# A change to a kernel

A Trainium2 kernel in Tile for eight cores. Each change is traced through the code before it is run; then its result is given, and at the end why.

## The inputs

From the reference program:

~~~python
kernel_name = 'mk_xattn_ffn_d1_seqx_r8_dc7007'
~~~

The reference program's inputs, by name, type and shape, before any split over the cores:

~~~text
x: bfloat16 [32, 64, 256]
ctx_2048: bfloat16 [32, 64, 256]
L0_xattn_Wq: bfloat16 [64, 64]
L0_xattn_bq: bfloat16 [64]
L0_xattn_Wk: bfloat16 [64, 64]
L0_xattn_bk: bfloat16 [64]
L0_xattn_Wv: bfloat16 [64, 64]
L0_xattn_bv: bfloat16 [64]
L0_xattn_Wo: bfloat16 [64, 64]
L0_xattn_bo: bfloat16 [64]
L0_ffn_w1: bfloat16 [704, 256]
L0_ffn_w2: bfloat16 [256, 704]
L0_ffn_w3: bfloat16 [704, 256]
~~~

## The kernel

This version passes the check below.

~~~python
import math
import ml_dtypes
import numpy as np
import concourse.bass as bass
import concourse.tile as tile
from concourse import mybir
F32 = mybir.dt.float32
BF16 = mybir.dt.bfloat16
F16 = mybir.dt.float16
ALU = mybir.AluOpType
ACTF = mybir.ActivationFunctionType
AX = mybir.AxisListType
NH, KC, T, C = 8, 8, 256, 64
HID = 704
HS = HID // 8
EPS = 1e-5
def input_shard_spec():
    ax = ("core_a", "core_b", "hbm")
    return {
        "x": (ax, None, None),
        "ctx_2048": (ax, None, None),
        "L0_ffn_w1": (ax, None),
        "L0_ffn_w3": (ax, None),
        "L0_ffn_w2": (None, ax),
    }
def _consts():
    inv = 1.0 / (10000.0 ** (np.arange(0, KC, 2, dtype=np.float32) / KC))
    ang = np.arange(T, dtype=np.float32)[None, :] * inv[:, None]
    cos, sin = np.cos(ang), np.sin(ang)
    r = np.arange(128) % 32
    f = r % 4
    qt = np.where((r < 16)[:, None], cos[f], sin[f])
    kt = np.where(((r // 8) % 2 == 0)[:, None], cos[f], sin[f])
    tabs = np.concatenate([qt, kt], axis=1).astype(np.float16)
    sel = np.zeros((2, 64, 256), np.float32)
    for h in range(NH):
        for rr in range(32):
            col = h * 32 + rr
            j = rr % 8
            for which in range(2):
                plain = (rr < 16) if which == 0 else ((rr // 8) % 2 == 0)
                if plain:
                    sel[which, h * 8 + j, col] = 1.0
                elif j < 4:
                    sel[which, h * 8 + j + 4, col] = -1.0
                else:
                    sel[which, h * 8 + j - 4, col] = 1.0
    pack = np.zeros((128, 1024), np.uint16)
    pack[0:64, 0:256] = sel[0].astype(ml_dtypes.bfloat16).view(np.uint16)
    pack[64:128, 0:256] = sel[1].astype(ml_dtypes.bfloat16).view(np.uint16)
    pack[:, 256:768] = tabs.view(np.uint16)
    pack[:, 768:896] = np.eye(128, dtype=np.float32).astype(ml_dtypes.bfloat16).view(np.uint16)
    pack[:, 896:1024] = np.eye(128, dtype=np.float16).view(np.uint16)
    return pack.view(ml_dtypes.bfloat16)
def kernel(tc, ins, outs):
    nc = tc.nc
    out = outs[0]
    pack_d = nc.inline_tensor(_consts(), "const_pack")
    ET = mybir.EngineType
    with (
        tc.sbuf_pool(name="cst", bufs=1) as cst,
        tc.sbuf_pool(name="wk", bufs=2) as wk,
        tc.sbuf_pool(name="pp", bufs=6) as ppool,
        tc.psum_pool(name="ps", bufs=1) as ps,
        tc.psum_pool(name="pj", bufs=2) as pjp,
        tc.psum_pool(name="pso", bufs=1) as pso,
        tc.psum_pool(name="pss", bufs=2) as pss,
    ):
        xs = cst.tile([128, 2, T], BF16, name="xs")
        cs = cst.tile([128, 2, T], BF16, name="cs")
        pack = cst.tile([128, 1024], BF16, name="pack")
        wqk = cst.tile([128, 64], BF16, name="wqk")
        wvo = cst.tile([64, 2, 64], BF16, name="wvo")
        bqk = cst.tile([128, 1], BF16, name="bqk")
        bvo = cst.tile([128, 2], BF16, name="bvo")
        w13 = cst.tile([HS, 2, 256], BF16, name="w13")
        w2s = cst.tile([128, 2, HS], BF16, name="w2s")
        wmine = cst.tile([128, 608], BF16, name="wmine")
        wall = cst.tile([128, 8, 608], BF16, name="wall")
        wsum = cst.tile([128, 4], F32, name="wsum")
        wsums = cst.tile([128, 8, 4], F32, name="wsums")
        every = [cst.tile([128, 8, T], BF16, name=f"every{p}") for p in range(2)]
        mine = [cst.tile([128, T], BF16, name=f"mine{p}") for p in range(2)]
        cc_ctx = tc.collective(
            replica_groups=[list(range(8))],
            shared_outs=[wsums[:], wall[:], every[0][:], every[1][:]],
            sems=4,
        )
        def col(n):
            return ins[f"L0_xattn_{n}"][:].rearrange("(a b) -> a b", b=1)
        sel = pack[:, 0:256]
        tabs = pack[:, 256:768].bitcast(F16).rearrange("q (a t) -> q a t", a=2)
        idb = pack[:, 768:896]
        idh = pack[:, 896:1024].bitcast(F16)
        mhalf = cst.tile([128, 1], F32, name="mhalf")
        phalf = cst.tile([128, 1], F32, name="phalf")
        ones = cst.tile([128, 128], F32, name="ones")
        scr = cst.tile([128, 1], F32, name="scr")
        wrm = cst.tile([128, 512], BF16, name="wrm")
        v9 = [cst.tile([128, 2, NH, 9], BF16, name=f"v9_{b}") for b in range(4)]
        woT = cst.tile([128, 128], F16, name="woT")
        poall = pso.tile([128, 2, 2, NH, 9], F32, name="poall")
        wqs = cst.tile([128, 256], F16, name="wqs")
        wks = cst.tile([128, 256], BF16, name="wks")
        wvT = cst.tile([128, 64], BF16, name="wvT")
        bias = cst.tile([128, 4], F32, name="bias")
        bo2 = cst.tile([128, 1], F32, name="bo2")
        wm = cst.tile([128, 3], F32, name="wm")
        wsc = cst.tile([128, 3], F32, name="wsc")
        xn = [cst.tile([128, T], F16, name=f"xn{p}") for p in range(2)]
        on = [cst.tile([128, 2, 128], F16, name=f"on{p}") for p in range(2)]
        S2 = (EPS / 127.0) ** 2
        def loads():
            nc.sync.dma_start(out=xs[:], in_=ins["x"].rearrange("(p a) c t -> (a c) p t", a=2))
            nc.scalar.dma_start(out=pack[:, 0:768], in_=pack_d[:, 0:768])
            nc.sync.dma_start(out=wqk[0:64, :], in_=ins["L0_xattn_Wq"][:, :])
            nc.sync.dma_start(out=cs[:], in_=ins["ctx_2048"].rearrange("(p a) c t -> (a c) p t", a=2))
            nc.sync.dma_start(out=bqk[0:64, :], in_=col("bq"))
            nc.sync.dma_start(out=w13[:, 0, :], in_=ins["L0_ffn_w1"][:, :])
            nc.sync.dma_start(out=w13[:, 1, :], in_=ins["L0_ffn_w3"][:, :])
            nc.sync.dma_start(out=w2s[:], in_=ins["L0_ffn_w2"].rearrange("(k q) h -> q k h", q=128))
            nc.sync.dma_start(out=pack[:, 768:1024], in_=pack_d[:, 768:1024])
            nc.sync.dma_start(out=wvo[:, 0, :], in_=ins["L0_xattn_Wv"][:, :])
            nc.sync.dma_start(out=wvo[:, 1, :], in_=ins["L0_xattn_Wo"][:, :])
            nc.gpsimd.dma_start(out=wqk[64:128, :], in_=ins["L0_xattn_Wk"][:, :])
            nc.gpsimd.dma_start(out=bqk[64:128, :], in_=col("bk"))
        def loads2():
            for i, n in enumerate(("bv", "bo")):
                for d in range(2):
                    nc.gpsimd.dma_start(out=bvo[d * 64 : d * 64 + 64, i : i + 1], in_=col(n))
        def fills():
            nc.vector.memset(wrm[:], 0.0)
            nc.vector.memset(mhalf[:], -0.5)
            nc.vector.memset(phalf[:], 0.5)
            nc.scalar.activation(out=scr[:], in_=mhalf[:], func=ACTF.Exp)
            nc.vector.memset(ones[:], 1.0)
            nc.vector.memset(wsum[:], 0.0)
            for b in range(4):
                nc.vector.memset(v9[b][:], 1.0)
            nc.vector.memset(wmine[:], 0.0)
            nc.vector.memset(woT[:], 0.0)
        def ln_stats(src, nm):
            st = wk.tile([128, 6], F32, name="st" + nm)
            mv = wk.tile([128, 2], F32, name="mv" + nm)
            nc.vector.bn_stats(out=st[:], in_=src)
            nc.vector.bn_aggr(out=mv[:], in_=st[:])
            return mv
        def ln1_a(p):
            mv = ln_stats(xs[:, p, :], "1")
            ve = wk.tile([128, 1], F32, name="ve1")
            rs = wk.tile([128, 1], F32, name="rs1")
            nc.vector.tensor_scalar(out=ve[:], in0=mv[:, 1:2], scalar1=EPS, scalar2=None, op0=ALU.add)
            nc.gpsimd.tensor_tensor(out=rs[:], in0=ve[:], in1=mhalf[:], op=ALU.pow)
            return mv, rs
        def ln1_b(p, mv, rs, eng):
            eng.tensor_scalar(out=xn[p][:], in0=xs[:, p, :], scalar1=mv[:, 0:1], scalar2=rs[:], op0=ALU.subtract, op1=ALU.mult)
        def warm(dst, n):
            for _ in range(n):
                nc.tensor.matmul(dst, lhsT=wrm[:, 0:128], rhs=wrm[:, 0 : dst.shape[-1]], start=True, stop=True)
        def prep_w(which):
            w = slice(which * 64, which * 64 + 64)
            pq = pjp.tile([128, 256], F32, name="pq", tag="j")
            for d in range(2):
                nc.tensor.matmul(pq[d * 64 : d * 64 + 64, :], lhsT=wqk[w, :], rhs=sel[w, :], start=True, stop=True)
            nc.scalar.activation(out=(wks if which else wqs)[:], in_=pq[:], func=ACTF.Copy)
        def prep_b():
            pb = [ps.tile([128, 2], F32, name="pb0", tag="m")[:], poall[:, 0, 0, 0, 0:2]]
            for which in range(2):
                w = slice(which * 64, which * 64 + 64)
                for j in range(2):
                    nc.tensor.matmul(pb[which][:, j : 1 + j], lhsT=sel[w, j * 128 : j * 128 + 128], rhs=bqk[w, :], start=True, stop=True)
                nc.vector.tensor_copy(out=bias[:, which * 2 : which * 2 + 2], in_=pb[which])
        def prep_vo():
            pvo = ps.tile([128, 512], F32, name="pvo", tag="m")
            for d in range(2):
                nc.tensor.matmul(pvo[d * 64 : d * 64 + 64, 0:64], lhsT=wvo[:, 0, :], rhs=idb[0:64, 0:64], start=True, stop=True)
                nc.tensor.matmul(pvo[d * 64 : d * 64 + 64, 64:128], lhsT=wvo[:, 1, :], rhs=idb[0:64, 0:64], start=True, stop=True)
            nc.vector.tensor_copy(out=wvT[:], in_=pvo[:, 0:64])
            for d in range(2):
                s = slice(d * 64, d * 64 + 64)
                nc.vector.tensor_copy(out=woT[s, s], in_=pvo[s, 64:128])
        def prep_bo():
            pbo = ps.tile([128, 512], F32, name="pbo", tag="m")
            nc.tensor.matmul(pbo[:, 0:1], lhsT=woT[:], rhs=bvo[:, 0:1], start=True, stop=True)
            nc.vector.tensor_tensor(out=bo2[:], in0=pbo[:, 0:1], in1=bvo[:, 1:2], op=ALU.add)
        strips = [[[cst.tile([128, 2, T], F16, name=f"st{p}{w}{j}") for j in range(2)] for w in range(2)] for p in range(2)]
        def rope_mm(b, which, j):
            p, a = b // 2, b % 2
            s = slice(a * 64, a * 64 + 64)
            pj = pjp.tile([128, T], F32, name="pj", tag="j")
            src = cs[s, p, :] if which else xn[p][s, :]
            nc.tensor.matmul(pj[:], lhsT=(wks if which else wqs)[s, j * 128 : j * 128 + 128], rhs=src, start=True, stop=True)
            def finish():
                nc.vector.scalar_tensor_tensor(
                    out=strips[p][which][j][:, a], in0=pj[:], scalar=bias[:, which * 2 + j : which * 2 + j + 1],
                    in1=tabs[:, which, :], op0=ALU.add, op1=ALU.mult,
                )
            return finish
        def rope(b, which, j):
            rope_mm(b, which, j)()
        def rope2(p, which, j):
            fs = [rope_mm(2 * p + a, which, j) for a in range(2)]
            for f in fs:
                f()
        def vproj(b):
            p, a = b // 2, b % 2
            s = slice(a * 64, a * 64 + 64)
            pv = ps.tile([128, 2, 64], F32, name="pv", tag="m")
            for st in range(2):
                nc.tensor.matmul(pv[:, st, :], lhsT=cs[s, p, st * 128 : st * 128 + 128], rhs=wvT[s, :], start=True, stop=True)
            nc.vector.tensor_copy(
                out=v9[b][:, :, :, 0:8].rearrange("q a h c -> q (a h) c"),
                in_=pv[:].rearrange("q a (h c) -> q (a h) c", c=8),
            )
        pS, pe = {}, {}
        def scores(e):
            b, hp = e // 4, e % 4
            pS[e] = pss.tile([128, 2, 2, T], F32, name="pS", tag="s")
            for st in range(2):
                for hh in range(2):
                    h = hp * 2 + hh
                    j, r = h // 4, slice((h % 4) * 32, (h % 4) * 32 + 32)
                    nc.tensor.matmul(
                        pS[e][:, hh, st, :], lhsT=strips[b // 2][1][j][r, b % 2, st * 128 : st * 128 + 128],
                        rhs=strips[b // 2][0][j][r, b % 2, :], start=True, stop=True, tile_position=((h % 4) * 32, 0),
                    )
        def expo(e):
            pe[e] = ppool.tile([128, 2, 2, T], BF16, name="pe")
            nc.scalar.activation(out=pe[e][:], in_=pS[e][:], func=ACTF.Exp, scale=1.0 / math.sqrt(KC))
        def pv_mm(e):
            b, hp = e // 4, e % 4
            for hh in range(2):
                h = hp * 2 + hh
                for tt in range(2):
                    for st in range(2):
                        nc.tensor.matmul(
                            poall[:, b % 2, tt, h, :], lhsT=pe[e][:, hh, st, tt * 128 : tt * 128 + 128],
                            rhs=v9[b][:, st, h, :], start=st == 0, stop=st == 1,
                        )
        def normalise(b):
            p, a = b // 2, b % 2
            po = poall[:, a]
            rd = wk.tile([128, 16], F32, name="rd")
            nc.vector.reciprocal(out=rd[:], in_=po.rearrange("q a h c -> q (a h) c")[:, :, 8])
            for tt in range(2):
                nc.vector.tensor_tensor(
                    out=on[p][:, tt, a * 64 : a * 64 + 64].rearrange("q (h c) -> q h c", c=8),
                    in0=po[:, tt, :, 0:8],
                    in1=rd[:, tt * 8 : tt * 8 + 8].unsqueeze(2).broadcast_to([128, 8, 8]), op=ALU.mult,
                )
        def absmax(dst, src):
            nc.vector.tensor_reduce(out=dst, in_=src, axis=AX.X, op=ALU.max, apply_absolute_value=True)
        class Ffn:
            def __init__(f, p, aux):
                f.p, f.aux = p, aux
                def t(n, w, dt=F32, np_=128):
                    return cst.tile([np_, w], dt, name=f"{n}_{p}")
                f.oT = t("oT", T, F16)
                f.x1, f.xc, f.xq = t("x1", T), t("xc", T), t("xq", T, F16)
                f.ve, f.se, f.rse, f.am, f.ac, f.ra, f.isx = (t(n, 1) for n in ("ve", "se", "rse", "am", "ac", "ra", "isx"))
                f.c0, f.c1, f.rc, f.ec, f.t0, f.t1, f.rh, f.c2 = (t(n, 1) for n in ("c0", "c1", "rc", "ec", "t0", "t1", "rh", "c2"))
                f.xqT = cst.tile([128, 2, 128], BF16, name=f"xqT_{p}")
                f.g, f.mg = t("g", HID), t("mg", 2)
                f.th = [t(f"th{ch}", 352) for ch in range(2)]
                f.hq = t("hq", HID, F16)
                f.hqT = cst.tile([HS, 8, 128], BF16, name=f"hqT_{p}")
                f.p13, f.pth = {}, {}
            def o_tr(f, pool, tag):
                f.pt = pool.tile([128, 2, 128], F16, name="ptO", tag=tag)
                for tt in range(2):
                    nc.tensor.transpose(f.pt[:, tt, :], on[f.p][:, tt, :], idh)
            def o_evac(f, act):
                src = f.pt[:].rearrange("q a b -> q (a b)")
                if act:
                    nc.scalar.activation(out=f.oT[:], in_=src, func=ACTF.Copy)
                else:
                    nc.vector.tensor_copy(out=f.oT[:], in_=src)
            def proj(f):
                f.px = pjp.tile([128, T], F32, name="px", tag="j")
                nc.tensor.matmul(f.px[:], lhsT=woT[:], rhs=f.oT[:], start=True, stop=True)
            def norm_a(f):
                nc.vector.scalar_tensor_tensor(out=f.x1[:], in0=f.px[:], scalar=bo2[:], in1=xs[:, f.p, :], op0=ALU.add, op1=ALU.add)
                mv = ln_stats(f.x1[:], "2")
                nc.vector.tensor_scalar(out=f.ve[:], in0=mv[:, 1:2], scalar1=EPS, scalar2=S2, op0=ALU.add, op1=ALU.mult)
                nc.gpsimd.tensor_tensor(out=f.se[:], in0=f.ve[:], in1=phalf[:], op=ALU.pow)
                f.aux.tensor_scalar(out=f.xc[:], in0=f.x1[:], scalar1=mv[:, 0:1], scalar2=None, op0=ALU.subtract)
            def norm_b(f):
                absmax(f.am[:], f.xc[:])
                nc.vector.tensor_scalar(out=f.ac[:], in0=f.am[:], scalar1=1.0 / 127.0, scalar2=f.se[:], op0=ALU.mult, op1=ALU.max)
                nc.vector.reciprocal(out=f.ra[:], in_=f.ac[:])
                f.aux.tensor_scalar(out=f.xq[:], in0=f.xc[:], scalar1=f.ra[:], scalar2=1536.0, op0=ALU.mult, op1=ALU.add)
                nc.vector.reciprocal(out=f.rse[:], in_=f.se[:])
                nc.gpsimd.tensor_scalar(out=f.isx[:], in0=f.ac[:], scalar1=f.rse[:], scalar2=EPS / 127.0, op0=ALU.mult, op1=ALU.mult)
                nc.gpsimd.tensor_tensor(out=f.c0[:], in0=f.isx[:], in1=wm[:, 0:1], op=ALU.mult)
                nc.gpsimd.tensor_tensor(out=f.c1[:], in0=f.isx[:], in1=wm[:, 1:2], op=ALU.mult)
            def x_tr(f):
                f.ptx = ps.tile([128, 2, 128], F16, name="ptx", tag="m")
                for dk in range(2):
                    nc.tensor.transpose(f.ptx[:, dk, :], f.xq[:, dk * 128 : dk * 128 + 128], idh)
            def x_evac(f):
                nc.vector.tensor_scalar(out=f.xqT[:], in0=f.ptx[:], scalar1=-1536.0, scalar2=None, op0=ALU.add)
            def bounds(f):
                nc.vector.reciprocal(out=f.rc[:], in_=f.c1[:])
                nc.gpsimd.tensor_scalar(out=f.ec[:], in0=f.rc[:], scalar1=EPS / 127.0, scalar2=None, op0=ALU.mult)
            def mm1(f, ch, which):
                if ch not in f.p13:
                    f.p13[ch] = pss.tile([128, 2, 512], F32, name=f"p13_{ch}", tag="s")
                for dk in range(2):
                    o = which * 176 + dk * 88
                    nc.tensor.matmul(
                        f.p13[ch][:, which, 0:352], lhsT=f.xqT[:, dk, :], rhs=wall[:, ch * 4 : ch * 4 + 4, o : o + 88],
                        start=dk == 0, stop=dk == 1,
                    )
            def silu(f, ch):
                nc.scalar.activation(out=f.th[ch][:], in_=f.p13[ch][:, 0, 0:352], func=ACTF.Silu, scale=f.c0[:])
            def gate(f, ch):
                nc.vector.tensor_tensor(out=f.g[:, ch * 352 : ch * 352 + 352], in0=f.th[ch][:], in1=f.p13[ch][:, 1, 0:352], op=ALU.mult)
            def gmax(f, ch):
                absmax(f.mg[:, ch : ch + 1], f.g[:, ch * 352 : ch * 352 + 352])
            def scale_a(f):
                nc.vector.tensor_scalar(out=f.t0[:], in0=f.mg[:, 0:1], scalar1=1.0 / 127.0, scalar2=f.ec[:], op0=ALU.mult, op1=ALU.max)
            def scale_b(f):
                nc.vector.tensor_scalar(out=f.t1[:], in0=f.mg[:, 1:2], scalar1=1.0 / 127.0, scalar2=f.t0[:], op0=ALU.mult, op1=ALU.max)
                nc.vector.reciprocal(out=f.rh[:], in_=f.t1[:])
            def hquant(f, ch, act):
                o = slice(ch * 352, ch * 352 + 352)
                if act:
                    nc.scalar.activation(out=f.hq[:, o], in_=f.g[:, o], func=ACTF.Copy, scale=f.rh[:], bias=1536.0)
                else:
                    nc.vector.tensor_scalar(out=f.hq[:, o], in0=f.g[:, o], scalar1=f.rh[:], scalar2=1536.0, op0=ALU.mult, op1=ALU.add)
            def c2s(f):
                nc.gpsimd.tensor_tensor(out=f.t0[:], in0=f.t1[:], in1=f.c1[:], op=ALU.mult)
                nc.gpsimd.tensor_tensor(out=f.c2[:], in0=f.t0[:], in1=wm[:, 2:3], op=ALU.mult)
            def h_tr(f, ch):
                f.pth[ch] = pjp.tile([HS, 4, 128], F16, name="pth", tag="j")
                for k in range(4):
                    kk = ch * 4 + k
                    nc.tensor.transpose(f.pth[ch][:, k, :], f.hq[:, kk * HS : kk * HS + HS], idh)
            def h_evac(f, ch, act):
                dst = f.hqT[:, ch * 4 : ch * 4 + 4, :]
                if act:
                    nc.scalar.activation(out=dst, in_=f.pth[ch][:], func=ACTF.Copy, bias=-1536.0)
                else:
                    nc.vector.tensor_scalar(out=dst, in0=f.pth[ch][:], scalar1=-1536.0, scalar2=None, op0=ALU.add)
            def mm2(f, ch):
                if ch == 0:
                    f.py = ps.tile([128, T], F32, name="py", tag="m")
                for k in range(ch * 4, ch * 4 + 4):
                    nc.tensor.matmul(f.py[:], lhsT=f.hqT[:, k, :], rhs=wall[0:HS, k, 352:608], start=k == 0, stop=k == 7)
            def out(f):
                nc.vector.scalar_tensor_tensor(out=mine[f.p][:], in0=f.py[:], scalar=f.c2[:], in1=f.x1[:], op0=ALU.mult, op1=ALU.add)
        def wsum_local(cc):
            junk = wk.tile([128, 256], BF16, name="junk")
            for i in range(2):
                nc.scalar.activation(out=junk[0:HS, :], in_=w13[:, i, :], func=ACTF.Abs, accum_out=wsum[0:HS, i : i + 1])
            nc.scalar.activation(out=junk[:, 0:176], in_=w2s[:].rearrange("q a b -> q (a b)"), func=ACTF.Abs, accum_out=wsum[:, 2:3])
            inc = cc.remote_dma_broadcast_einops(wsums[:], wsum[:], remote_sem=cc.sems[0], repeat="R p f -> S p R f")
            cc.wait_inc(cc.sems[0], inc, acquire=[wsums[:]])
        def wquant(cc):
            pw = ps.tile([128, 512], F32, name="pw", tag="m")
            nc.tensor.matmul(pw[:, 0:32], lhsT=ones[:], rhs=wsums[:].rearrange("q r f -> q (r f)"), start=True, stop=True)
            wt = wk.tile([128, 3], F32, name="wt")
            nc.vector.tensor_reduce(out=wt[:], in_=pw[:, 0:32].rearrange("q (r f) -> q f r", f=4)[:, 0:3, :], axis=AX.X, op=ALU.add)
            nc.vector.tensor_scalar(out=wm[:], in0=wt[:], scalar1=1.0 / (HID * 256), scalar2=EPS, op0=ALU.mult, op1=ALU.max)
            nc.vector.reciprocal(out=wsc[:], in_=wm[:])
            yield
            for i in range(2):
                nc.gpsimd.tensor_scalar(out=w13[:, i, :], in0=w13[:, i, :], scalar1=wsc[0:HS, i : i + 1], scalar2=192.0, op0=ALU.mult, op1=ALU.add)
            f2 = w2s[:].rearrange("q a b -> q (a b)")
            nc.gpsimd.tensor_scalar(out=f2, in0=f2, scalar1=wsc[:, 2:3], scalar2=192.0, op0=ALU.mult, op1=ALU.add)
            yield
            f13 = w13[:].rearrange("q a b -> q (a b)")
            nc.vector.tensor_scalar(out=f13, in0=f13, scalar1=193.0, scalar2=191.0, op0=ALU.min, op1=ALU.max)
            nc.vector.tensor_scalar(out=f2, in0=f2, scalar1=193.0, scalar2=191.0, op0=ALU.min, op1=ALU.max)
            yield
            pt = ps.tile([128, 1024], BF16, name="ptw", tag="m")
            for i in range(2):
                for dk in range(2):
                    o = i * 176 + dk * 88
                    nc.tensor.transpose(pt[:, o : o + 88], w13[:, i, dk * 128 : dk * 128 + 128], idb[0:HS, 0:HS])
            for dk in range(2):
                nc.tensor.transpose(pt[0:HS, 352 + dk * 128 : 352 + dk * 128 + 128], w2s[:, dk, :], idb)
            nc.vector.tensor_scalar(out=wmine[:, 0:352], in0=pt[:, 0:352], scalar1=-192.0, scalar2=None, op0=ALU.add)
            nc.vector.tensor_scalar(out=wmine[0:HS, 352:608], in0=pt[0:HS, 352:608], scalar1=-192.0, scalar2=None, op0=ALU.add)
            inc = cc.remote_dma_broadcast_einops(wall[:], wmine[:], remote_sem=cc.sems[1], repeat="R p f -> S p R f")
            cc.wait_inc(cc.sems[1], inc, acquire=[wall[:]])
            yield
        def gather(cc, p):
            inc = cc.remote_dma_broadcast_einops(every[p][:], mine[p][:], remote_sem=cc.sems[2 + p], repeat="R p f -> S p R f")
            cc.wait_inc(cc.sems[2 + p], inc, acquire=[every[p][:]])
            dst = out.rearrange("(r p a) c t -> p (a c) r t", p=2, a=2)
            nc.sync.dma_start(out=dst[p], in_=every[p][:])
        with cc_ctx as cc, tc.manual_schedule(engines={ET.PE, ET.Activation, ET.DVE, ET.Pool, ET.SP}):
            loads()
            fills()
            wd = pss.tile([128, 512], F32, name="pw0", tag="s")[:]
            wh = wd[:, 0:256]
            warm(wd, 6)
            st0 = ln1_a(0)
            loads2()
            prep_w(0)
            warm(wh, 2)
            prep_w(1)
            ln1_b(0, *st0, nc.vector)
            warm(wh, 1)
            prep_b()
            q0 = rope_mm(0, 0, 0)
            warm(wh, 1)
            k0 = rope_mm(0, 1, 0)
            q0()
            k0()
            warm(wd, 2)
            q1 = rope_mm(0, 0, 1)
            warm(wd, 1)
            scores(0)
            scores(1)
            k1 = rope_mm(0, 1, 1)
            q1()
            k1()
            wsum_local(cc)
            expo(0)
            expo(1)
            prep_vo()
            vproj(0)
            rope(1, 0, 0)
            rope(1, 1, 0)
            wq = wquant(cc)
            f0 = Ffn(0, nc.gpsimd)
            f1 = Ffn(1, nc.vector)
            def ln1():
                ln1_b(1, *ln1_a(1), nc.gpsimd)
            R = lambda *a: (lambda: rope(*a))
            R2 = lambda *a: (lambda: rope2(*a))
            WQ = lambda: next(wq)
            V = lambda b: (lambda: vproj(b))
            N = lambda b: (lambda: normalise(b))
            P = lambda e: (lambda: pv_mm(e))
            side = {
                0: [P(0), R(1, 0, 1), R(1, 1, 1)],
                1: [P(1), ln1, V(1)],
                2: [P(2), R2(1, 1, 0)],
                3: [P(3), WQ],
                4: [P(4), N(0), R2(1, 0, 0), WQ],
                5: [P(5), prep_bo, R2(1, 1, 1), WQ],
                6: [P(6), WQ, V(2)],
                7: [P(7), R2(1, 0, 1)],
                8: [P(8), N(1), V(3)],
                9: [P(9), lambda: f0.o_tr(ps, "m"), lambda: f0.o_evac(False)],
                10: [P(10), f0.proj],
                11: [P(11), f0.norm_a],
                12: [P(12), N(2), f0.norm_b],
                13: [P(13)],
                14: [P(14), f0.x_tr, f0.x_evac, f0.bounds, lambda: f0.mm1(0, 0), lambda: f0.mm1(0, 1)],
                15: [],
            }
            for e in range(16):
                if e + 2 < 16:
                    scores(e + 2)
                    expo(e + 2)
                for f in side[e]:
                    f()
            pv_mm(15)
            f0.mm1(1, 0)
            normalise(3)
            f1.o_tr(ps, "m")
            f0.mm1(1, 1)
            f1.o_evac(True)
            f1.proj()
            f0.silu(0)
            f0.silu(1)
            f1.norm_a()
            f0.gate(0)
            f1.norm_b()
            f1.x_tr()
            f0.gate(1)
            f1.x_evac()
            f0.gmax(0)
            f0.gmax(1)
            f1.mm1(0, 0)
            f1.mm1(0, 1)
            f1.mm1(1, 0)
            f1.mm1(1, 1)
            f0.scale_a()
            f0.scale_b()
            f1.silu(0)
            f0.hquant(0, False)
            f0.c2s()
            f0.h_tr(0)
            f1.bounds()
            f1.gate(0)
            f1.silu(1)
            f0.hquant(1, True)
            f0.h_tr(1)
            f1.gmax(0)
            f1.gate(1)
            f0.h_evac(0, True)
            f0.h_evac(1, True)
            f1.gmax(1)
            f1.scale_a()
            f1.scale_b()
            f0.mm2(0)
            f0.mm2(1)
            f1.hquant(0, False)
            f1.hquant(1, True)
            f1.c2s()
            f0.out()
            gather(cc, 0)
            f1.h_tr(0)
            f1.h_tr(1)
            f1.h_evac(0, False)
            f1.h_evac(1, True)
            f1.mm2(0)
            f1.mm2(1)
            f1.out()
            gather(cc, 1)
~~~

## The check

Each version is built for the chip and then run in the instruction-level simulator with its race detector on. The run must end, and the outputs must be finite and agree with the reference within bounds. A version can fail by a data race, a semaphore race, a deadlock, NaN or inf, wrong values, a read of memory that it has not written, or a refusal by the build. The simulator fills memory that was never written with NaN and refuses most reads of bytes that still belong to an earlier tile. Tile gives a tile its slot at its first write; tiles of one tag take their slots in the order in which the code first writes them, while other ready work may be reordered; a deadlock over slots is found when the kernel is built.

## Change 1, to the kernel above

~~~diff
--- before.py
+++ after.py
@@ -409,12 +409,11 @@
             k0 = rope_mm(0, 1, 0)
             q0()
             k0()
-            warm(wd, 2)
+            warm(wd, 1)
             q1 = rope_mm(0, 0, 1)
-            warm(wd, 1)
+            k1 = rope_mm(0, 1, 1)
             scores(0)
             scores(1)
-            k1 = rope_mm(0, 1, 1)
             q1()
             k1()
             wsum_local(cc)
@@ -436,22 +435,22 @@
             N = lambda b: (lambda: normalise(b))
             P = lambda e: (lambda: pv_mm(e))
             side = {
-                0: [P(0), R(1, 0, 1), R(1, 1, 1)],
-                1: [P(1), ln1, V(1)],
-                2: [P(2), R2(1, 1, 0)],
-                3: [P(3), WQ],
-                4: [P(4), N(0), R2(1, 0, 0), WQ],
-                5: [P(5), prep_bo, R2(1, 1, 1), WQ],
-                6: [P(6), WQ, V(2)],
-                7: [P(7), R2(1, 0, 1)],
-                8: [P(8), N(1), V(3)],
-                9: [P(9), lambda: f0.o_tr(ps, "m"), lambda: f0.o_evac(False)],
-                10: [P(10), f0.proj],
-                11: [P(11), f0.norm_a],
-                12: [P(12), N(2), f0.norm_b],
-                13: [P(13)],
-                14: [P(14), f0.x_tr, f0.x_evac, f0.bounds, lambda: f0.mm1(0, 0), lambda: f0.mm1(0, 1)],
-                15: [],
+                0: [],
+                1: [P(0), R(1, 0, 1), R(1, 1, 1)],
+                2: [P(1), ln1, V(1)],
+                3: [P(2), R2(1, 1, 0)],
+                4: [P(3), R2(1, 1, 1)],
+                5: [P(4), N(0), WQ],
+                6: [P(5), R2(1, 0, 0), WQ],
+                7: [P(6), R2(1, 0, 1), V(2)],
+                8: [P(7), WQ, prep_bo],
+                9: [P(8), N(1), lambda: f0.o_tr(ps, "m"), V(3)],
+                10: [P(9), lambda: f0.o_evac(False), f0.proj, WQ],
+                11: [P(10), f0.norm_a],
+                12: [P(11), f0.norm_b],
+                13: [P(12), N(2), f0.x_tr, f0.x_evac, f0.bounds],
+                14: [P(13)],
+                15: [P(14), lambda: f0.mm1(0, 0), lambda: f0.mm1(0, 1), lambda: P(15)()],
             }
             for e in range(16):
                 if e + 2 < 16:
@@ -459,17 +458,17 @@
                     expo(e + 2)
                 for f in side[e]:
                     f()
-            pv_mm(15)
+            nc.scalar.activation(out=scr[:], in_=mhalf[:], func=ACTF.Silu)
             f0.mm1(1, 0)
             normalise(3)
             f1.o_tr(ps, "m")
             f0.mm1(1, 1)
-            f1.o_evac(True)
+            f1.o_evac(False)
             f1.proj()
             f0.silu(0)
             f0.silu(1)
+            f0.gate(0)
             f1.norm_a()
-            f0.gate(0)
             f1.norm_b()
             f1.x_tr()
             f0.gate(1)
~~~

### Trace

1. Hunks in order.
 - Prologue: `warm(wd, 2)` becomes `warm(wd, 1)`, the later `warm(wd, 1)` goes, and `k1 = rope_mm(0, 1, 1)` moves before `scores(0)`. Touches tag "j" (2 slots) and tag "s" (2 slots).
 - `side` table: each `P(e)` runs one trip later. WQ stages move to trips 5, 6, 8, 10; `R2(1, 1, 1)` to 4; `R2(1, 0, 0)` to 6; `prep_bo` to 8; `o_tr` and `V(3)` to 9; `o_evac` and `proj` to 10; `N(2)`, `x_tr`, `x_evac` and `bounds` to 13. Touches tag "m" (1 slot), tag "j", `poall`, `strips`, and the `pp` pool (6 slots).
 - Tail: `pv_mm(15)` moves into trip 15, a Silu on `scr` is added, `f1.o_evac(True)` becomes `False`, and `f0.gate(0)` precedes `f1.norm_a()`.

2. Prologue, tag "j". q0 and k0 hold the two slots and are read by `q0()` and `k0()`. Then q1 and k1 take the two slots, both written before `q1()` and `k1()`. Their predecessors' readers stand earlier in DVE order, so each slot is freed. `scores(0)` reads `strips[0][*][0]`, written by `q0()` and `k0()`. Tag "s": `wd` has its last write before `scores(0)`, so `scores(0)` and `scores(1)` find the second slot and then wd's. Nothing blocks here.

3. Do the delayed exponentials overrun `pp`? Trip e writes `pe[e+2]` and then reads `pe[e-1]`. At trip 4, `pe[6]` is the seventh tile and needs the slot of `pe[0]`, read by P(0) in trip 1. The live tiles are at most `pe[e-1]..pe[e+2]`, four out of six. At trip 15, P(14) and P(15) both run. Fine.

4. `poall` halves. P(3) is in trip 4 and N(0) in trip 5. P(8), the first to overwrite half 0, is in trip 9. P(7) is in trip 8, N(1) in 9, and P(12) in 13. P(11) is in 12 and N(2) in 13. P(15) precedes `normalise(3)`. Every accumulation pair is completed by adjacent matmuls, so the bank-wide clear of has_written bits that the Trainium skill's PSUM page describes hits no open group. Data order holds.

5. `v9`: V(1) in trip 2 precedes P(4) in 5, V(2) in 7 precedes P(8) in 9, and V(3) in 9 precedes P(12) in 13. `wall`: the fourth WQ in trip 10 precedes `mm1` in 15. `bo2`: `prep_bo` in 8 precedes `norm_a` in 11. `wm`: WQ in 5 precedes `norm_b` in 12. All are written before use.

6. Are the `strips` written before `scores` reads them? The loop runs `scores(e + 2)` before `side[e]`.
 - `scores(4)`, trip 2: `strips[0]`, j=0, a=1, from the prologue's `rope(1, 0, 0)` and `rope(1, 1, 0)`.
 - `scores(6)`, trip 4: j=1, a=1, from trip 1.
 - `scores(8)`, trip 6: b=2, hp=0, h=0 and 1, so j=0. It reads `lhsT=strips[1][1][0]`, written by `R2(1, 1, 0)` in trip 3, and `rhs=strips[1][0][0][r, 0, :]`. The only writer of the latter is `R2(1, 0, 0)`, now in `side[6]`, which follows `scores(8)` in the same trip. The old table had it in trip 4.
 - `scores(10)`, trip 8: j=1, from trips 4 and 7. Good.
 So `scores(8)` reads bytes of `strips[1][0][0]` that no instruction has written. `scores(9)`, in trip 7, comes after the writer. The finding stands: a read of unwritten SBUF, visible when that matmul runs, unless something stops the kernel sooner.

7. Tag "m", one slot, trip by trip. Trip 2: pv for V(1), copied inside V(1). Trip 5: `pw`, reduced inside the same WQ. Trip 7: pv. Trip 8: the third WQ is only the clamp, and `prep_bo` uses and reads its tile. Trip 9: `f0.o_tr(ps, "m")` writes `ptO` on PE. Next is `V(3)`, whose `pv = ps.tile(... tag="m")` is first written by a PE matmul. Trip 10: `f0.o_evac(False)` reads `ptO` by `nc.vector.tensor_copy`.
 Does anything free `ptO` before V(3) needs its slot? Its only reader is that trip-10 copy. The pv matmul waits for the slot; V(3)'s own `nc.vector.tensor_copy` waits for the pv matmul; and `o_evac`'s copy stands behind V(3)'s copy on DVE.

8. Could reordering let `o_evac` go first? The block is under `tc.manual_schedule(engines={ET.PE, ET.Activation, ET.DVE, ET.Pool, ET.SP})`, which names DVE and PE, so the hand-written order is taken as the order on both. The cycle is then PE pv matmul → release of `ptO` → DVE `o_evac` copy → DVE V(3) copy → PE pv matmul. The old table had V(3) in trip 8 and `o_tr` directly followed by `o_evac` in trip 9, so it had no such cycle. This is a slot deadlock, found while the build allocates slots.

9. Remaining "m" use: trip 10 `ptw` comes after `o_evac`. Trip 13 `ptx` is written and read in that trip. Tail: `f1.o_tr` is followed by `f1.o_evac(False)` with only `f0.mm1(1, 1)`, a tag "s" tile, between. No second cycle.

10. Tail. The new Silu writes `scr` and reads `mhalf`, both SBUF F32 and set earlier; legal. `f1.o_evac(False)` is a DVE read of F16 PSUM into SBUF; legal. `f0.gate(0)` before `norm_a` needs `f0.silu(0)`, already issued on ScalarE, so DVE waits without a cycle. Tag "s": `p13_0` in trip 15 and `p13_1` reuse the slots of pS 14 and 15, whose `expo` reads come earlier.

11. Weighing. Two faults are found. The unwritten rhs of `scores(8)` would show at run time in the simulator. The single-slot cycle of `ptO` and pv in trips 9 and 10 is met at build time, before any simulation. The printed lines do not show whether the builder objects to a read without a writer while tracing, so that stays the main rival. The forecast is a refusal by deadlock on the "m" slot, with the unwritten read second.

Verdict before the run: it deadlocks (chance of passing: 2 in 100).

### Result

The version deadlocked.

~~~text
concourse.bass_interp.DeadlockException: Deadlock detected!
Tile pv_548 (needed by I-549, InstMatmult from kernel.py::210) is waiting for a slot of tag 'm' of pool 'ps' (bufs=1); all of that tag's slots are held by ptO_545.
If the tiles on a line above must be live at the same time, raise bufs= for their tag or give some of them another tag.
Core 0, ins I-550, InstMatmult from kernel.py::210 deadlocked waiting for instruction I-549, InstMatmult from kernel.py::210 to start in instruction I-550
Core 0, ins I-551, InstTensorCopy from kernel.py::211 deadlocked waiting for instruction I-549, InstMatmult from kernel.py::210 to complete in instruction I-551
Core 0, ins I-551, InstTensorCopy from kernel.py::211 deadlocked waiting for instruction I-550, InstMatmult from kernel.py::210 to complete in instruction I-551
Core 0, ins I-553, InstMatmult from kernel.py::223 deadlocked waiting for instruction I-550, InstMatmult from kernel.py::210 to start in instruction I-553
Core 0, ins I-554, InstMatmult from kernel.py::223 deadlocked waiting for instruction I-553, InstMatmult from kernel.py::223 to start in instruction I-554
Core 0, ins I-555, InstMatmult from kernel.py::223 deadlocked waiting for instruction I-554, InstMatmult from kernel.py::223 to start in instruction I-555
Core 0, ins I-556, InstMatmult from kernel.py::223 deadlocked waiting for instruction I-555, InstMatmult from concourse/kernel
~~~

## Trying a fix

Steps 7 and 8 found it: pv_548, first written by I-549, needs the only "m" slot, held by ptO_545; copy I-551 waits behind. The message is cut. V(3) must precede o_tr; the second fault, step 6's `scores(8)`, needs `R2(1, 0, 0)` before trip 6.

~~~diff
--- before.py
+++ after.py
@@ -440,10 +440,10 @@
                 2: [P(1), ln1, V(1)],
                 3: [P(2), R2(1, 1, 0)],
-                4: [P(3), R2(1, 1, 1)],
+                4: [P(3), R2(1, 0, 0)],
                 5: [P(4), N(0), WQ],
-                6: [P(5), R2(1, 0, 0), WQ],
+                6: [P(5), R2(1, 1, 1), WQ],
                 7: [P(6), R2(1, 0, 1), V(2)],
                 8: [P(7), WQ, prep_bo],
-                9: [P(8), N(1), lambda: f0.o_tr(ps, "m"), V(3)],
+                9: [P(8), N(1), V(3), lambda: f0.o_tr(ps, "m")],
                 10: [P(9), lambda: f0.o_evac(False), f0.proj, WQ],
                 11: [P(10), f0.norm_a],
~~~

V(3) now copies pv out before ptO takes the slot, and `o_evac` precedes ptw in trip 10. The swapped ropes give `scores(8)` its operand in trip 4 and `scores(10)` its own in trips 6 and 7; ln1 in trip 2 still precedes both query ropes. No tile or byte is added. The remaining risk is a hidden ordering fault in the delayed tail, where the slot counts look sound. Chance of passing: 92 in 100.

The patched version passed the check.

The passing run confirms that the patched table builds without the slot deadlock and gives right values. It tested both mends together, so neither the swap nor its need is proven alone, and the patched version was not run on a chip. The patch cures both faults. It gives up the change's place for `R2(1, 0, 0)`, which returns to trip 4; trip 5 would also do. It also moves `R2(1, 1, 1)` from trip 4 to trip 6, which neither fault requires. `V(3)` could instead return to trip 8. The sentence that `V(3)` must precede `o_tr` is too strict: `V(3)` could also stand after `o_evac` in trip 10, still before P(12) in trip 13.

## Why change 1 failed

The deciding rule is that, under `tc.manual_schedule`, a tile's last reader must not stand behind work that waits for that tile's slot. The single slot comes from `bufs=1` in the code; the pinned order comes from the engines that the schedule names. Before the change `V(3)` was in trip 8 and `o_evac` directly followed `o_tr`. The second fault's rule is that a strip's writer must precede its `scores` trip; `R2(1, 0, 0)` stood in trip 4.

On a chip. The build stops while the instructions are being ordered, so no program exists and nothing reaches a chip.

The trace in hindsight. The forecast of a deadlock was right. Steps 7 and 8 decided it, and step 8's reading of `manual_schedule` as fixing the written order fits the result.

Step 1 is false where it lists `o_tr` as moving to trip 9 and `proj` as moving to trip 10, but both were already in those trips; of the four entries it names there, only `V(3)` (from trip 8) and `o_evac` (from trip 9) moved.

Step 6's second fault is real by the code, but no run showed it. The patched version has `R2(1, 0, 0)` in trip 4, so it lacks the fault. Step 11's rival, that the builder would object to that read first, did not come about: the slot deadlock was reported.

To carry over. When a side table is re-timed around a PSUM tag with one slot under a manual schedule, look at each tile of that tag that is first written between another's first write and its last read, and check that this last read does not wait, by engine order or by data, for the newer tile's first write; check also that each strip's writer still precedes the `scores` trip that reads it.
